# A change to a kernel

A Trainium2 kernel in Tile for eight cores. Each change is traced through the code before it is run; then its result is given, and at the end why.

## The inputs

From the reference program:

~~~python
kernel_name = 'mk_conv_preact_d1_conv_nchw256_r2_33fb9d'
_drawn_inputs = setup_float32
def setup_float32(seed: int=0):
    np.random.seed(seed)
    _w = jnp.asarray
    def _rec_inputs():
        import jax
        import jax.numpy as jnp
        _gk = jax.random.key(0)
        x = -0.0003929 + 0.9999 * jax.random.normal(jax.random.fold_in(_gk, 1), (32, 128, 32, 32), jnp.float32)
        return x
    x = _rec_inputs()
    def _L0_conv_setup():
        import jax, jax.numpy as jnp
        import numpy as np
        KERNEL = 3
        PAD = KERNEL // 2
        def cal_wfft_ortho(weight, n, cout, cin):
            nf = n // 2 + 1
            vfft = jnp.fft.rfft2(weight, s=(n, n), norm='ortho')
            vfft = jnp.transpose(vfft, (2, 3, 0, 1))
            vH = jnp.conj(jnp.swapaxes(vfft, -1, -2))
            wfft = vH @ vfft
            perturb_ratio = 1e-05
            eps = jnp.mean(jnp.diagonal(wfft, axis1=-2, axis2=-1), axis=-1) * perturb_ratio
            m = wfft.shape[-1]
            wfft = wfft + eps[..., None, None] * jnp.eye(m, dtype=wfft.dtype)
            N = vfft.shape[-2]
            I = jnp.eye(N, dtype=wfft.dtype)
            ortho = I - 2.0 * (vfft @ jnp.linalg.solve(wfft, vH))
            ortho = ortho[:, :, :cout, :cin]
            return ortho.reshape(n * nf, cout, cin)
        key = jax.random.key(0)
        k1, k2, k3 = jax.random.split(key, 3)
        B, C, H = (32, 128, 32)
        x = jax.random.normal(k1, (B, C, H, H), dtype=jnp.float32)
        weight = jax.random.normal(k2, (C, C - 1, KERNEL, KERNEL), dtype=jnp.float32) * 0.05
        bias = jax.random.normal(k3, (C,), dtype=jnp.float32) * 0.01
        return {'x': x, 'weight': weight, 'bias': bias}
    _L0_conv_all = _L0_conv_setup()
    _L0_conv_in = {k: v for k, v in _L0_conv_all.items() if k in ('weight', 'bias')}
    del _L0_conv_all
    return {'x': x, 'L0_conv_weight': _L0_conv_in['weight'], 'L0_conv_bias': _L0_conv_in['bias']}
def setup_float32(seed=0):
    import zlib
    import numpy as np
    out = dict(_drawn_inputs(seed))
    spreads = {}
    factors = {}
    for name, (base, spread) in spreads.items():
        noise = np.random.default_rng([zlib.crc32(name.encode()), seed]).standard_normal(out[name].shape)
        drawn = base * np.exp(spread * noise) if base else spread * noise
        out[name] = jnp.asarray(drawn.astype(out[name].dtype))
    for name, factor in factors.items():
        out[name] = (out[name] * factor).astype(out[name].dtype)
    return out
def setup_inputs():
    return {k: jnp.asarray(v).astype(jnp.bfloat16) for k, v in setup_float32(0).items()}
~~~

## The kernel

This version passes the check below. Parts that the changes do not touch are left out, as marked.

~~~python
import contextlib
import numpy as np
import ml_dtypes
import concourse.bass as bass
from concourse import mybir
from concourse.libnrt import (
    PhysicalAddress,
    get_dma_mask_from_physical,
    logical_to_physical_core_id,
)
from concourse.kernels.custom_comms.mesh import (
    tile_mesh_alltoall_device,
    tile_mesh_einops_device,
)
F32 = mybir.dt.float32
BF = mybir.dt.bfloat16
OP = mybir.AluOpType
ACT = mybir.ActivationFunctionType
AX = mybir.AxisListType
NF = 34
NS = 19
G = 4
NL = NS * G
GROUPS = [list(range(8))]
SCHED = {mybir.EngineType.PE, mybir.EngineType.Activation, mybir.EngineType.DVE}
def input_shard_spec():
    return {"x": (("core_a", "core_b", "hbm"), None, None, None)}
def _freqs():
    fr = []
    for kw in range(18):
        for kh in range(18 if kw in (0, 17) else NF):
            fr.append((kh, kw))
    return fr
# ... lines 34 to 80 left out
def kernel(tc, ins, outs):
# ... lines 82 to 87 left out
    inv_d = nc.inline_tensor(inv_np, name="t_inv")
# ... lines 89 to 95 left out
    J = np.zeros((32, 32))
    J[:16, 16:] = -np.eye(16)
    J[16:, :16] = np.eye(16)
    JT = np.kron(np.eye(4), J.T).astype(np.float32)
    jt_d = nc.inline_tensor(JT, name="t_jt")
    eye16 = np.concatenate([np.eye(16), np.zeros((16, 16))], 0)
    eye_np = np.ascontiguousarray(np.broadcast_to(np.tile(eye16, (4, 1))[:, None, :], (128, NS, 16))).astype(bf)
    eye_d = nc.inline_tensor(eye_np, name="t_eye")
    c_dram = nc.dram_tensor("c_scr", [128, 25, 128], F32)
    g_dram = nc.dram_tensor("g_scr", [8, 16, 2, G, NS, 32], BF)
    u_dram = nc.dram_tensor("u_scr", [128, 4096], BF)
    pid = nc.sync.partition_id()
    off = {}
    cur = 0
    def lay(name, size):
        nonlocal cur
        off[name] = cur
        cur += (size + 31) // 32 * 32
# ... lines 114 to 132 left out
    X = off["X"]
# ... lines 134 to 139 left out
    ):
        idb = cst.tile([128, 128], BF, name="idb")
        jt = cst.tile([128, 128], F32, name="jt")
        lane = cst.tile([58, 128], F32, name="lane")
        epst = cst.tile([13, 128], F32, name="epst")
        eps_f = cst.tile([128, 5], F32, name="eps_f")
        eye = cst.tile([128, NS, 16], BF, name="eye")
        def t(name, shape, dt, o):
            return pool.tile(shape, dt, name=name, tag="%s_%d" % (name, o), offset=o)
        def pc(shape, dt=F32, name="pc"):
            return pcr.tile(shape, dt, name=name, tag="pc")
        def pb(shape, dt=F32, name="pb"):
            return pbg.tile(shape, dt, name=name, tag="pb")
# ... lines 153 to 157 left out
        nid = cst.tile([128, 128], F32, name="nid")
# ... lines 159 to 168 left out
        SK = t("SK", [128, 25, 128], F32, off["Y0"] + 8192)
        dtmp = t("dtmp", [128, 13, 128], F32, off["Y0"] + 8192 + 12800)
        dg = cst.tile([128, 13], F32, name="dg")
        ones = cst.tile([128, 1], F32, name="ones")
# ... lines 173 to 175 left out
        for lo, hi in ((0, 8), (8, 13), (13, 21), (21, 25)):
# ... lines 177 to 195 left out
        trs = cst.tile([13, 1], F32, name="trs")
# ... lines 197 to 199 left out
        erow = cst.tile([1, 128], F32, name="erow")
# ... lines 201 to 207 left out
        nidb = cst.tile([128, 128], BF, name="nidb")
        nc.gpsimd.tensor_copy(nidb[:], nid[:])
        hidb = cst.tile([128, 128], BF, name="hidb")
        nc.gpsimd.tensor_scalar_mul(hidb[:], nid[:], -0.5)
        jtb = cst.tile([128, 128], BF, name="jtb")
        nc.gpsimd.tensor_copy(jtb[:], jt[:])
        side = []
        def acopy(out, in_):
            side.append(nc.scalar.copy(out, in_))
            return side[-1]
        def aneg(out, in_):
            side.append(nc.scalar.mul(out, in_, -1.0))
            return side[-1]
# ... lines 221 to 231 left out
        def load_C(k):
            Jk = 128 - 16 * k
            Ct[k] = C = t("C%d" % k, [58, 16, Jk], F32, off["YS0"] if k == 0 else off["C"] + (4096 if k == 5 else 0))
            i = slice(16 * k, 16 * k + 16)
            nc.scalar.dma_start(out=C[25:26], in_=id_f_d[i, 16 * k :].rearrange("(o i) j -> o i j", o=1))
            src = c_dram[i, :, 16 * k :]
            nc.sync.dma_start(out=C[0:25], in_=src.rearrange("i d j -> d i j"))
            return_ = nc.sync.dma_start(out=C[32:57], in_=src.rearrange("i d j -> d i j"))
            As[k] = t("At%d" % k, [128, Jk + 1, 32], F32, at_off[k])
            At[k] = As[k][:, 0:Jk, :]
            return return_
# ... lines 243 to 261 left out
        def flip_A(k, b):
            if b < 8 - k:
                nc.vector.transpose(As[k][:, 16 * b : 16 * b + 16, :], As[k][:, 16 * b + 1 : 16 * b + 17, :])
        def leaf_w():
            W = t("W", [128, 2, 16, 32], F32, off["W"])
            nc.gpsimd.memset(W[:, :, :, 16:32], 0.0)
            nc.gpsimd.memset(W[:, 0, :, :].rearrange("p i j -> p (i j)")[:, 16:512:33], 1.0)
            return W
        def bc(v, n, w):
            return v.to_broadcast([128, 2, n, w])
# ... lines 272 to 289 left out
        def planes(e, W, lo, hi):
            MP, tt = fin_["MP"], fin_["tt"]
            tb = tt[:, lo:hi].unsqueeze(2).to_broadcast([128, hi - lo, 16])
            for pl in (0, 1):
                e.tensor_mul(MP[:, lo:hi, pl, :], tb, W[:, 1 - pl, lo:hi, 16:32])
        def leaf(k, W):
            dt = F32 if k < 7 else BF
            fin_["dv"] = dv = t("dv", [128, 16], F32, off["small"])
            fin_["r"] = t("r", [128, 16], F32, off["small"] + 64)
            fin_["tt"] = t("tt", [128, 16], F32, off["small"] + 128)
            fin_["rr"] = t("rr", [128, 16], F32, off["small"] + 192)
            for p in range(16):
                n = 15 - p
                if p == R1:
                    fin_["MP"] = MP = t("MP", [128, 16, 4, 16], dt, off["T0"])
                    nc.scalar.activation(fin_["r"][:, 0:R1], dv[:, 0:R1], ACT.Sqrt, scale=-1.0)
                    list(newton(nc.gpsimd, W, 0, R1, k))
                    planes(nc.gpsimd, W, 0, R1)
# ... lines 308 to 311 left out
                w = 16
                T0 = t("T0", [128, 2, n, w], F32, off["T0"] if p < R1 else off["T0"] + 4096 + 0)
                T1 = t("T1", [128, 2, n, w], F32, off["T1"] if p < R1 else off["T0"] + 4096 + 640)
                T2 = t("T2", [128, 2, n, w], F32, off["T2"] if p < R1 else off["T0"] + 4096 + 1280)
                row = W[:, :, p, p + 1 : p + 1 + w].unsqueeze(2)
                cr = W[:, 0, p + 1 : 16, p].unsqueeze(2).to_broadcast([128, n, w])
                ci = bc(W[:, 1, p + 1 : 16, p].unsqueeze(1).unsqueeze(3), n, w)
                nc.vector.tensor_mul(T0[:, 0], row[:, 0].to_broadcast([128, n, w]), cr)
                nc.vector.reciprocal(dv[:, p : p + 1], W[:, 0, p, p : p + 1])
                nc.vector.tensor_mul(T1[:], bc(row, n, w), ci)
                nc.vector.tensor_mul(T0[:, 1], row[:, 1].to_broadcast([128, n, w]), cr)
                nc.vector.tensor_sub(T2[:, 0], T1[:, 1], T0[:, 0])
                nc.vector.scalar_tensor_tensor(out=T2[:, 1], in0=T0[:, 1], scalar=-1.0, in1=T1[:, 0], op0=OP.mult, op1=OP.subtract)
                for c in (0, 1):
                    sub = W[:, c, p + 1 : 16, p + 1 : p + 1 + w]
                    nc.vector.scalar_tensor_tensor(out=sub, in0=T2[:, c], scalar=dv[:, p : p + 1], in1=sub, op0=OP.mult, op1=OP.add)
            return dv
        def tr_M(Mtmp, blk, st, lo, hi):
            return nc.vector.transpose(
                Mtmp[:, 16 * blk + lo : 16 * blk + hi, :],
                fin_["MP"][:, lo:hi, st : st + 2, :].rearrange("p i c j -> p i (c j)"),
            )
        def finish(k, W, dv):
            MP = fin_["MP"]
            Mtmp = t("Mtmp", [128, 48, 32], F32 if k < 7 else BF, off["Mtmp"])
            nc.scalar.activation(fin_["r"][:, R1:], dv[:, R1:], ACT.Sqrt, scale=-1.0)
            st = newton(nc.vector, W, R1, 16, k)
            with tc.issue_after(fin_["end"].ins):
                tr_M(Mtmp, 2, 0, 0, R1)
            next(st)
# ... lines 342 to 346 left out
            tr_M(Mtmp, 2, 0, R1, 16)
            return Mtmp, tr_M(Mtmp, 1, 1, R1, 16)
        MTbd = t("MTbd", [128, NS, G, 32], F32, off["MTbd"])
        MTb = t("MTb", [128, NS, G, 32], BF, off["MTb"])
        nc.gpsimd.memset(MTbd[:], 0.0)
        nc.gpsimd.memset(MTb[:].rearrange("p s q c -> p (s q c)").bitcast(F32), 0.0)
        AM = t("AM", [128, G, NS, 16], F32, off["AM"])
        nc.gpsimd.memset(AM[:], 0.0)
        def spread_M(Mtmp, dst, e):
            for g in range(G):
                src = Mtmp[32 * g : 32 * g + 32, 16:48, 0:NS].rearrange("p c s -> p s c")
                (nc.gpsimd.tensor_copy if g == 3 else e)(dst[32 * g : 32 * g + 32, :, g, :], src)
        Y, YS, YSb, Z = {}, {}, {}, {}
        psS = pss.tile([128, 16, 32], F32, name="psS", tag="psS")
        def chunks(k):
            return [c for c in range(2) if k > 4 * c]
        def alloc_chunk(c):
            if c == 0:
                Y[0] = t("Y0", [128, G, NS, 112], F32, off["Y0"])
            else:
                Y[1] = t("Y1", [128, G, NS, 48], F32, X + 16768)
            for g in range(G):
                nc.gpsimd.memset(Y[c][:, g], 0.0)
        def ycols(c, k, k1=8):
            b = 16 + 64 * c
            return slice(16 * k - b, 16 * k1 - b)
        def rounds(N):
            nb, s0, res = 512 // N, 0, []
            while s0 < NS:
                m = min(2 * nb, NS - s0)
                h = (m + 1) // 2
                res.append((s0, h, m - h))
                s0 += m
            return res
        def views(ps, s0, h, h2, N):
            if h == h2:
                return [(ps[:, 0:2, 0 : h * N].rearrange("p b (s j) -> p b s j", j=N), s0, s0 + 2 * h)]
            res = [(ps[:, 0:1, 0 : h * N].rearrange("p b (s j) -> p b s j", j=N), s0, s0 + h)]
            if h2:
                res.append((ps[:, 1:2, 0 : h2 * N].rearrange("p b (s j) -> p b s j", j=N), s0 + h, s0 + h + h2))
            return res
        def bank(ps, s0, h, h2, N):
            for b, lo, m in ((0, s0, h), (1, s0 + h, h2)):
                if m:
                    yield lo, lo + m, ps[:, b, 0 : m * N].rearrange("p (s j) -> p s j", j=N)
        thirds = [(0, 8), (8, 16), (16, 19)]
        def turn(c, k, ps, s0, s1, e):
            nc.tensor.matmul(ps[:], lhsT=jt[:], rhs=Y[c][:, :, s0:s1, ycols(c, k, k + 1)], start=True, stop=True)
            return e(YS[c][:, :, s0:s1, 1, :], ps[:])
        def prep_YS(k):
            for c in chunks(k):
                YS[c] = t("YS%d" % c, [128, G, NS, 2, 16], F32, off["YS%d" % c])
                if k == 4 * c + 1:
                    nc.gpsimd.memset(YS[c][:], 0.0)
                    continue
                fin_["prep"] = nc.gpsimd.tensor_copy(YS[c][:, :, :, 0, :], Y[c][:, :, :, ycols(c, k, k + 1)])
                for s0, s1 in thirds:
                    turn(c, k, pc([128, G, s1 - s0, 16]), s0, s1, acopy)
        def keep_warm(n, v):
            for _ in range(n):
                nc.tensor.matmul(
                    psS[:, :, 0:NS],
                    lhsT=idb[:],
                    rhs=v.bitcast(BF)[:, 1:2].unsqueeze(2).to_broadcast([128, 16, NS]),
                    start=True,
                    stop=True,
                )
        def last_pe():
            return next(i for i in reversed(nc.cur_bb.bb.instructions) if i.engine == mybir.EngineType.PE)
        def crit(k, Mtmp):
            c = k // 4
            P = slice(32 * (k % 4), 32 * (k % 4) + 32)
            last = {}
            quarters = [list(range(q, NS, 4)) for q in range(G)]
            def factor_mm(ps, cols):
                for tq in range(5):
                    for q in range(G):
                        s = 4 * tq + q
                        if s < NS:
                            nc.tensor.matmul(
                                ps[q // 2][32 * q : 32 * q + 32, tq],
                                lhsT=Mtmp[:, cols, s],
                                rhs=AM[:, :, s, :],
                                start=True,
                                stop=True,
                                tile_position=(0, 32 * q),
                            )
            def evac(v, q, ps):
                m = len(quarters[q])
                return (nc.scalar.copy if q >= 2 else nc.vector.tensor_copy)(
                    YS[c][P, :, q::4, v, :], ps[q // 2][32 * q : 32 * q + 32, 0:m].rearrange("p t g j -> p g t j")
                )
            if k >= 5:
# ... lines 440 to 443 left out
                keep_warm(3, fin_["MP"][:, 15, 3, 0:1])
            psM = [pc([128, 5, G, 16], name="psm") for _ in range(2)]
            factor_mm(psM, slice(16, 48))
            tr_M(Mtmp, 0, 2, 0, 16)
            flips = ([(k + 1, b) for b in range(7 - k)] if k < 4 else []) + ([(k + 2, b) for b in range(6 - k)] if 3 <= k < 6 else [])
            flips = flips[::-1]
            def flip(n):
                for _ in range(min(n, len(flips))):
                    flip_A(*flips.pop())
            flip(1)
            psJ = pb([128, 2, 512], name="psj")
            psJ = [psJ[:, h, 0 : 5 * G * 16].rearrange("p (t g j) -> p t g j", t=5, g=G) for h in range(2)]
            factor_mm(psJ, slice(0, 32))
            for q in (0, 2, 1, 3):
                evac(0, q, psM)
            ns = NS if k else 32
            nc.tensor.matmul(psS[:, :, 0:ns], lhsT=nid[:], rhs=At[k + 1][:, 0:16, 0:ns], start=True, stop=False)
            for q in (0, 2, 1, 3):
                i = evac(1, q, psJ)
            last["act"] = i
            flip(3)
            for q in (0, 2, 1, 3):
                for s in quarters[q]:
                    for g in range(G):
                        last["pe"] = nc.tensor.matmul(
                            psS[32 * g : 32 * g + 32, :, s],
                            lhsT=YS[c][:, g, s],
                            rhs=YS[c][:, g, s, 0, :],
                            start=False,
                            stop=s == 15,
                            tile_position=(0, 32 * g),
                        )
            flip(9)
            W = leaf_w()
            nc.vector.transpose(W[:, :, :, 0:16].rearrange("p c i j -> p j (c i)"), psS[:])
            return W, last
        def cast_YS(k):
            for cc in chunks(k):
                YSb[cc] = t("YSb%d" % cc, [128, G, NS, 32], BF, off["YSb%d" % cc])
                nc.gpsimd.tensor_copy(YSb[cc][:], YS[cc][:].rearrange("p g s c i -> p g s (c i)"))
        def seed_T(k):
            if k % 4:
                c = k // 4
                P = slice(32 * (k % 4), 32 * (k % 4) + 32)
                nc.gpsimd.tensor_copy(
                    YSb[c][P].rearrange("p g s i -> p (g s) i"),
                    nidb[P, P].unsqueeze(1).to_broadcast([32, NL, 32]),
                )
                for g in range(G):
                    nc.gpsimd.tensor_copy(Z[c][P, g, :, 32:64], Gk[32 * g : 32 * g + 32, k])
        def rest_Y(k, Mtmp):
            Jr = 128 - 16 * (k + 2)
            c = k // 4
            P = slice(32 * (k % 4), 32 * (k % 4) + 32)
            for s0, h, h2 in rounds(Jr):
                ps = pb([128, 2, 512], name="psy")
                for lo, hi, v in bank(ps, s0, h, h2, Jr):
                    for s in range(lo, hi):
                        for g in range(G):
                            nc.tensor.matmul(
                                v[32 * g : 32 * g + 32, s - lo, :],
                                lhsT=MTbd[:, s, g, :],
                                rhs=At[k][:, 32:, s],
                                start=True,
                                stop=True,
                                tile_position=(0, 32 * g),
                            )
                for v, lo, hi in views(ps, s0, h, h2, Jr):
                    for g in range(G):
                        nb = v.shape[1]
                        acopy(
                            Y[c][P, g, lo:hi, ycols(c, k + 2)].rearrange("p (b s) j -> p b s j", b=nb),
                            v[32 * g : 32 * g + 32],
                        )
        def rest_S(k):
            schur(k + 1, k // 4, 1)
            for g in range(G):
                Pg = slice(32 * g, 32 * g + 32)
                nc.gpsimd.tensor_copy(AM[Pg, g], At[k + 1][Pg, 16:32, 0:NS].rearrange("p j s -> p s j"))
        def schur(m, cc, b0):
            N = 128 - 16 * (m + b0)
            j = slice(16 * b0, 128 - 16 * m)
            for s0, h, h2 in rounds(N):
                ps = pb([128, 2, 512], name="pss")
                for lo, hi, v in bank(ps, s0, h, h2, N):
                    nc.tensor.matmul(v, lhsT=nid[:], rhs=At[m][:, j, lo:hi].rearrange("p j s -> p s j"), start=True, stop=False)
                    for s in range(lo, hi):
                        for g in range(G):
                            nc.tensor.matmul(
                                v[32 * g : 32 * g + 32, s - lo, :],
                                lhsT=YS[cc][:, g, s],
                                rhs=Y[cc][:, g, s, ycols(cc, m + b0)],
                                start=False,
                                stop=s == hi - 1,
                                tile_position=(0, 32 * g),
                            )
                for v, lo, hi in views(ps, s0, h, h2, N):
                    aneg(At[m][:, j, lo:hi].rearrange("p j (b s) -> p b s j", b=v.shape[1]), v)
        Tts = {}
        def aux_T(k):
            N = 32 + 16 * k
            c = k // 4
            if k % 4 == 0:
                wd = 128 if c == 0 else 192
                Z[c] = t("Z%d" % c, [128, G, NS, wd], BF, off["Z0"] if c == 0 else X + 31360)
                for g in range(G):
                    for s0, s1 in ((0, 10), (10, NS)):
                        nc.gpsimd.memset(Z[c][:, g, s0:s1].rearrange("p s j -> p (s j)").bitcast(F32), 0.0)
            Tts[k] = Tt = t("Tt", [128, NS, N + 16], BF, off["Tt"])
            nc.gpsimd.tensor_copy(Tt[:, :, N : N + 16], eye[:])
            if k == 0:
                nc.gpsimd.tensor_copy(Tt[:, :, 0:32], Gk[:, 0])
            else:
                ch = chunks(k)[::-1]
                for s0, h, h2 in rounds(N):
                    ps = pb([128, 2, 512], name="pst")
                    for lo, hi, v in bank(ps, s0, h, h2, N):
                        for s in range(lo, hi):
                            for ci, cc in enumerate(ch):
                                n = min(N, 96) if cc == 0 else N
                                for g in range(G):
                                    nc.tensor.matmul(
                                        v[32 * g : 32 * g + 32, s - lo, 0:n],
                                        lhsT=YSb[cc][:, g, s, :],
                                        rhs=Z[cc][:, g, s, 32 : 32 + n],
                                        start=ci == 0,
                                        stop=ci == len(ch) - 1 and k != 4,
                                        tile_position=(0, 32 * g),
                                    )
                            if k == 4:
                                nc.tensor.matmul(v[:, s - lo, 0:32], lhsT=nidb[:], rhs=Gk[:, k, s], start=False, stop=True)
                    for v, lo, hi in views(ps, s0, h, h2, N):
                        aneg(Tt[:, lo:hi, 0:N].rearrange("p (b s) j -> p b s j", b=v.shape[1]), v)
        def aux_Z(k, Mtmp):
            Tt = Tts[k]
            c = k // 4
            P = slice(32 * (k % 4), 32 * (k % 4) + 32)
            N2 = 48 + 16 * k
            for s0, h, h2 in rounds(N2):
                ps = pb([128, 2, 512], name="psz")
                for lo, hi, v in bank(ps, s0, h, h2, N2):
                    for s in range(lo, hi):
                        nc.tensor.matmul(v[:, s - lo, :], lhsT=MTb[:, s].rearrange("p q c -> p (q c)"), rhs=Tt[:, s, :], start=True, stop=True)
                for v, lo, hi in views(ps, s0, h, h2, N2):
                    for g in range(G):
                        acopy(
                            Z[c][P, g, lo:hi, 32 : 32 + N2].rearrange("p (b s) j -> p b s j", b=v.shape[1]),
                            v[32 * g : 32 * g + 32],
                        )
            if k in (3, 6):
                K = 128 if k == 3 else 96
                for s0 in range(0, NS, 4):
                    s1 = min(NS, s0 + 4)
                    ps = pc([128, G, s1 - s0, 32])
                    nc.tensor.matmul(ps[0:K], lhsT=jtb[0:K, 0:K], rhs=Z[c][0:K, :, s0:s1, 32:64], start=True, stop=True)
                    acopy(Z[c][0:K, :, s0:s1, 0:32], ps[0:K])
        nc.sync.dma_start(out=c_dram[0:16, :, :], in_=SK[0:16])
        ld = load_C(0)
        with tc.issue_after(ld.ins):
            ridge = nc.sync.dma_start(out=lane[25:26, :], in_=erow[:])
        with tc.issue_after(ridge.ins):
            bulk = nc.sync.dma_start(out=c_dram[16:128, :, :], in_=SK[16:128])
        W = leaf_w()
        ps = pb([128, 2, 512], name="psw")[:, :, 0:256].rearrange("p v (i j) -> p v i j", j=16)
        for v, r in ((0, slice(0, 26)), (1, slice(32, 57))):
            nc.tensor.matmul(ps[:, v], lhsT=lane[r], rhs=Ct[0][r, :, 0:16], start=True, stop=True, tile_position=(32 * v, 0))
        nc.vector.tensor_scalar_mul(W[:, :, :, 0:16], ps, -1.0)
        mmA = gen_A(0)
        for b in range(1, 8):
            flip_A(0, b)
        for g in range(G):
            Pg = slice(32 * g, 32 * g + 32)
            nc.scalar.copy(AM[Pg, g], At[0][Pg, 16:32, 0:NS].rearrange("p j s -> p s j"))
        alloc_chunk(0)
        M = {0: finish(0, W, leaf(0, W))[0]}
# ... lines 619 to 622 left out
        bsb = cst.tile([128, 1], BF, name="bsb")
        nc.scalar.dma_start(out=bsb[:], in_=bias[:].rearrange("(c o) -> c o", o=1))
        Ef = t("Ef", [128, 8, 8, 2, NL], BF, off["Z0"])
        with tc.issue_after(bulk.ins):
            nc.sync.dma_start(out=Ef[:], in_=fwd_d[:, :, :, :, :])
        st = cst.tile([128, 4, 2], F32, name="st")
        bst = cst.tile([128, 2, nc.vector.BN_STATS_DIM], F32, name="bst")
        mv = cst.tile([128, 4, 2], F32, name="mv")
        m2 = cst.tile([128, 4], F32, name="m2")
# ... lines 632 to 637 left out
        nc.vector.tensor_add(st[:, :, 1], mv[:, :, 1], m2[:])
        gps = pc([128, 4, 2])
        nc.tensor.matmul(gps[:], lhsT=grp[:], rhs=st[:], start=True, stop=True)
        gm = cst.tile([128, 4], F32, name="gm")
        gv = cst.tile([128, 4], F32, name="gv")
        rs = cst.tile([128, 4], F32, name="rs")
        gb_ = cst.tile([128, 4], F32, name="gb_")
        s1 = cst.tile([128, 4], F32, name="s1")
        b1 = cst.tile([128, 4], F32, name="b1")
# ... lines 647 to 653 left out
        nc.vector.tensor_scalar(s1[:], rs[:], -1.0, 1.0, op0=OP.mult, op1=OP.add)
        nc.vector.scalar_tensor_tensor(out=b1[:], in0=gb_[:], scalar=-1.0, in1=bsb[:].to_broadcast([128, 4]), op0=OP.mult, op1=OP.add)
        gbf = t("gbf", [128, 4, 1024], BF, off["Gk"])
        for b in range(4):
            nc.gpsimd.tensor_scalar(gbf[:, b, :], xb[:, b, :], rs[:, b : b + 1], gb_[:, b : b + 1], op0=OP.mult, op1=OP.add)
        u0 = t("u0", [128, 4, 1024], BF, off["YS1"])
        for b in range(4):
            nc.gpsimd.tensor_scalar(u0[:, b, :], xb[:, b, :], s1[:, b : b + 1], b1[:, b : b + 1], op0=OP.mult, op1=OP.add)
        u1 = t("u1", [128, 4, 2, 512], BF, X + 30976)
        for b in range(4):
            nc.gpsimd.tensor_add(u1[:, b, 0], u0[:, b, 0:512], u0[:, b, 1023:511:-1])
            nc.gpsimd.tensor_sub(u1[:, b, 1], u0[:, b, 0:512], u0[:, b, 1023:511:-1])
        with tc.issue_after(mmA.ins):
            gT = t("gT", [128, 8, 4, 128], BF, X + 39168)
            for b in range(4):
                for h in range(2):
                    ps = pc([128, 4, 128], BF)
                    for j in range(4):
                        sc = 4 * h + j
                        nc.tensor.transpose(ps[:, j, :], gbf[:, b, 128 * sc : 128 * sc + 128], idb[:])
                    nc.scalar.copy(gT[:, 4 * h : 4 * h + 4, b, :], ps[:])
            Gh = t("Gh", [128, 8, 2 * NL, 4], BF, X + 47360)
            for b in range(4):
                for r0 in range(0, 8, 3):
                    rn = min(3, 8 - r0)
                    ps = pc([128, rn, 2 * NL])
                    for sc in range(8):
                        nc.tensor.matmul(
# ... lines 682 to 686 left out
                        )
                    nc.scalar.copy(Gh[:, r0 : r0 + rn, :, b], ps[:])
        Gr = t("Gr", [128, 8, 2 * NL * 4], BF, off["Z0"])
        tile_mesh_alltoall_device(
            tc, Gr[:], Gh[:].rearrange("p r f b -> p r (f b)"), replica_groups=GROUPS
        )
        Go = t("Go", [128, 2 * NL, 8, 4], BF, off["YS1"])
        nc.gpsimd.tensor_copy(Go[:, 0:56], Gr[:, :, 0:224].rearrange("p r (f b) -> p f r b", b=4))
        nc.scalar.copy(Go[:, 56:], Gr[:, :, 224:].rearrange("p r (f b) -> p f r b", b=4))
        for k in range(8):
            nc.sync.dma_start(
                out=g_dram[k].rearrange("i c g s b -> i (c g s b)"),
                in_=Go[16 * k : 16 * k + 16].rearrange("p f r b -> p (f r b)"),
            )
        Gk = t("Gk", [128, 8, NS, 32], BF, off["Gk"])
        for g in range(G):
            for c in range(2):
                ldG = nc.sync.dma_start(
                    out=Gk[32 * g + 16 * c : 32 * g + 16 * c + 16],
                    in_=g_dram[:, :, c, g, :, :].rearrange("k i s b -> i k s b"),
                )
        with tc.issue_after(load_C(1).ins):
            nc.sync.dma_start(out=u_dram[:, :], in_=u1[:].rearrange("p b c s -> p (b c s)"))
        gen_A(1)
        prep_YS(1)
        pes = []
        for k in range(7):
            if k == 4:
                alloc_chunk(1)
            with contextlib.ExitStack() as st_:
                if fin is not None:
                    st_.enter_context(tc.issue_after(fin.ins))
                for i in pes if k >= 5 else []:
                    st_.enter_context(tc.issue_after(i))
                st_.enter_context(tc.manual_schedule(engines=SCHED))
                W, last = crit(k, M[k])
            dv = leaf(k + 1, W)
            side.clear()
            pes.clear()
            ms = {0: [2], 1: [3], 2: [4, 5], 3: [6], 4: [7]}.get(k, [])
            with tc.issue_after(last["pe"].ins), tc.issue_after(last["act"].ins):
                for m in ms:
                    with tc.issue_after(ldG.ins):
                        load_C(m)
                if k < 6:
                    spread_M(M[k], MTbd, acopy)
                if k == 1:
                    aux_Z(0, M[0])
                    pes.append(last_pe())
                spread_M(M[k], MTb, nc.gpsimd.tensor_copy)
                aux_T(k)
                pes.append(last_pe())
                if k < 6:
                    rest_Y(k, M[k])
                    pes.append(last_pe())
                cast_YS(k + 1)
                if k < 6:
                    rest_S(k)
                    pes.append(last_pe())
                    prep_YS(k + 2)
                    pes.append(last_pe())
                with tc.issue_after(fin_["prep"].ins) if k < 6 else contextlib.nullcontext():
                    seed_T(k + 1)
                    pes.append(last_pe())
                if 3 <= k < 6:
                    schur(k + 2, 0, 0)
                for m in ms:
                    gen_A(m)
                    pes.append(last_pe())
            with contextlib.ExitStack() as st_:
                for i in side[-6:]:
                    st_.enter_context(tc.issue_after(i.ins))
                M[k + 1], fin = finish(k + 1, W, dv)
            if k:
                with tc.issue_after(last["pe"].ins), tc.issue_after(last["act"].ins):
                    aux_Z(k, M[k])
                    pes.append(last_pe())
        aux_T(7)
        Tt = Tts[7]
        TJ = t("TJ", [128, NS, 64], BF, off["C"])
        nc.gpsimd.tensor_copy(TJ[:, :, 32:64], Tt[:, :, 0:32])
        for s0, s1 in ((0, 10), (10, NS)):
            ps = pc([128, s1 - s0, 32], name="pj")
            nc.tensor.matmul(ps[:], lhsT=jtb[:], rhs=Tt[:, s0:s1, 0:32], start=True, stop=True)
            acopy(TJ[:, s0:s1, 0:32], ps[:])
        Pp = t("Pp", [128, G, NS, 64], BF, off["Y0"] + 10240)
        for g0 in (0, 2):
            for s0, s1 in thirds:
                ps = pb([128, 2, 8, 64], name="psx")
                for s in range(s0, s1):
                    for g in (g0, g0 + 1):
                        lo, hi = ps[0:64, g - g0, s - s0, :], ps[64:128, g - g0, s - s0, :]
                        nc.tensor.matmul(lo, lhsT=Z[1][0:96, g, s, 64:128], rhs=Z[1][0:96, g, s, 0:64], start=True, stop=False, tile_position=(0, 0))
                        nc.tensor.matmul(hi, lhsT=Z[1][0:96, g, s, 128:192], rhs=Z[1][0:96, g, s, 0:64], start=True, stop=True, tile_position=(0, 64))
                        nc.tensor.matmul(lo, lhsT=Z[0][:, g, s, 64:128], rhs=Z[0][:, g, s, 0:64], start=False, stop=True, tile_position=(0, 0))
                acopy(Pp[:, g0 : g0 + 2, s0:s1], ps[:, :, 0 : s1 - s0])
        MH = t("MH", [128, NS, G, 32], BF, off["MTbd"])
        with tc.issue_after(last["pe"].ins):
            nc.gpsimd.memset(MH[:].rearrange("p s q c -> p (s q c)").bitcast(F32), 0.0)
        for g in range(G):
            src = M[7][32 * g : 32 * g + 32, 16:48, 0:NS].rearrange("p c s -> p s c")
            (nc.scalar.copy, nc.vector.tensor_copy)[g % 2](MTb[32 * g : 32 * g + 32, :, g, :], src)
        MQ = t("MQ", [128, 16, 3, 16], BF, off["AM"])
        Mc = t("Mc", [128, 32, 32], BF, off["MTbd"] + 4864)
        tb = fin_["tt"][:].unsqueeze(1).to_broadcast([128, 16, 16])
        for pl, c, sg in ((2, 1, 1.0), (1, 0, 1.0), (0, 1, -1.0)):
            nc.vector.scalar_tensor_tensor(
                out=MQ[:, :, pl, :], in0=tb, scalar=sg, in1=W[:, c, :, 16:32].rearrange("p i j -> p j i"), op0=OP.mult, op1=OP.mult
            )
        for st_ in (0, 1):
            nc.vector.transpose(
                Mc[:, 16 - 16 * st_ : 32 - 16 * st_, :], MQ[:, :, st_ : st_ + 2, :].rearrange("p j c i -> p j (c i)")
            )
        for g in range(G):
            src = Mc[32 * g : 32 * g + 32, :, 0:NS].rearrange("p c s -> p s c")
            (nc.gpsimd.tensor_copy if g == 3 else nc.vector.tensor_copy)(MH[32 * g : 32 * g + 32, :, g, :], src)
        def lanes_mm(name, L, R, o):
            D = t(name, [128, NS, 64], BF, o)
            for ti, (s0, s1) in enumerate(thirds):
                ps = pc([128, s1 - s0, 64], name="psq")
                for s in range(s0, s1):
                    nc.tensor.matmul(ps[:, s - s0], lhsT=L[:, s].rearrange("p q c -> p (q c)"), rhs=R[:, s], start=True, stop=True)
                (nc.vector.tensor_copy if ti == 1 else nc.scalar.copy)(D[:, s0:s1], ps[:])
            return D
        Zp = lanes_mm("Zp", MTb, TJ, off["C"] + 2432)
        Q = lanes_mm("Q", MH, Zp, off["T0"] + 2048)
        Einv = t("Einv", [128, 2, 5, 512], BF, off["Y0"])
        nc.sync.dma_start(out=Einv[:], in_=inv_d[:, :, :, :])
        u1 = t("u1", [128, 4, 2, 512], BF, X + 19456)
        nc.sync.dma_start(out=u1[:].rearrange("p b c s -> p (b c s)"), in_=u_dram[:, :])
        Xs = t("Xs", [128, 32, 2 * NL], BF, X)
        for g0 in (0, 2):
            for s0, s1 in thirds:
                n = s1 - s0
                ps = pb([128, 2, 8, 64], name="psx")
                for g in (g0, g0 + 1):
                    nc.tensor.matmul(ps[:, g - g0, 0:n], lhsT=idb[:], rhs=Pp[:, g, s0:s1], start=True, stop=False)
                for s in range(s0, s1):
                    for g in (g0, g0 + 1):
                        P = slice(32 * g, 32 * g + 32)
                        for h in (0, 64):
                            nc.tensor.matmul(
                                ps[h : h + 64, g - g0, s - s0, :],
                                lhsT=Tt[P, s, 32 + h : 96 + h],
                                rhs=Q[P, s, :],
                                start=False,
                                stop=s == s1 - 1,
                                tile_position=(32 * g, h),
                            )
                for g in (g0, g0 + 1):
                    f0 = g * NS + s0
                    (nc.vector.tensor_copy if g % 2 else nc.scalar.copy)(
                        Xs[:, :, 2 * f0 : 2 * (f0 + n)].rearrange("p b (f c) -> p f c b", c=2),
                        ps[:, g - g0, 0:n, :].rearrange("p f (c b) -> p f c b", c=2),
                    )
        Xr = t("Xr", [128, 4, 16 * NL], BF, X + 9728)
        tile_mesh_einops_device(
            tc,
            Xr[:].rearrange("p b (r f) -> p b r f", r=8),
            Xs[:].rearrange("p (r b) f -> p r b f", r=8),
            rearrange="R p S b f -> S p b R f",
            replica_groups=GROUPS,
        )
        Xt = t("Xt", [128, 4, 2, 5, 128], BF, off["Y0"] + 20480)
        ob = t("ob", [128, 4, 1024], BF, X + 27648)
        def turn_X(b):
            for c in range(2):
                for q0, q1 in ((0, 4), (4, 5)):
                    kn = 128 if q0 == 0 else 96
                    ps = pc([128, 4, 128], BF, name="pst")
                    for q in range(q0, q1):
                        src = Xr[:, b, c + 256 * q : 256 * q + 2 * kn : 2]
                        nc.tensor.transpose(ps[0:kn, q - q0, :], src, idb[:])
                    o, i = Xt[0:kn, b, c, q0:q1], ps[0:kn, 0 : q1 - q0, :]
                    e = eps_f[0:kn, q0:q1].unsqueeze(2).to_broadcast([kn, q1 - q0, 128])
                    if q0:
                        nc.scalar.activation(o, i, ACT.Copy, scale=eps_f[0:kn, 4:5])
                    else:
                        nc.vector.tensor_mul(o, i, e)
        turn_X(0)
        for b in range(4):
            ps = pb([128, 2, 512], name="pso")
            for c in (0, 1):
                for q in range(5):
                    kn = 128 if q < 4 else 96
                    nc.tensor.matmul(ps[:, c, :], lhsT=Xt[0:kn, b, c, q, :], rhs=Einv[0:kn, c, q, :], start=q == 0, stop=False)
                nc.tensor.matmul(ps[:, c, :], lhsT=hidb[:], rhs=u1[:, b, 1 - c, :], start=False, stop=True)
                if c == 0:
                    od = t("od", [128, 512], F32, X + 35840 + 2048 * (b % 2))
                    nc.scalar.copy(od[:], ps[:, 0, :])
            nc.vector.tensor_add(ob[:, b, 0:512], ps[:, 1, :], od[:])
            nc.vector.tensor_sub(ob[:, b, 1023:511:-1], ps[:, 1, :], od[:])
            if b < 3:
                turn_X(b + 1)
        ev = t("ev", [128, 8, 4, 1024], BF, off["YS0"])
        ov = out[:, :, :, :].rearrange("(r b) c h w -> b c r (h w)", b=4)
        with tc.collective(replica_groups=GROUPS, shared_outs=[ev[:]], sems=4) as cc:
            for arm in tc.SwitchCoreId([mybir.EngineType.Pool, mybir.EngineType.SP], n=256):
                rank = arm.logical % 8
                root = arm.logical - rank
                phys = [logical_to_physical_core_id(root + r, arm.node_id_4, trn_type="TRN2") for r in range(8)]
                masks = [get_dma_mask_from_physical(p, phys[0]) for p in phys]
                if rank:
                    to = PhysicalAddress.from_phys(phys[0], node_id=arm.node_id_4)
                    for b in range(4):
                        cc.remote_dma(
                            ev[:, rank, b],
                            ob[:, b],
                            remote_sem=cc.sems[b],
                            pid=to.pnc,
                            routing_id=to.rid,
                            dma_engine_mask=masks[rank],
                        )
                else:
                    cc.wait_entry_barrier(synchronizes=[ev[:]])
                    arrivals = sum(bin(m).count("1") for m in masks[1:])
                    for b in range(4):
                        nc.sync.dma_start(out=ov[b, :, 0], in_=ob[:, b])
                        cc.wait_inc(cc.sems[b], arrivals, acquire=[ev[:, 1:8, b]])
                        nc.sync.dma_start(out=ov[b, :, 1:8], in_=ev[:, 1:8, b])
~~~

## The check

Each version is built for the chip and then run in the instruction-level simulator with its race detector on. The run must end, and the outputs must be finite and agree with the reference within bounds. A version can fail by a data race, a semaphore race, a deadlock, NaN or inf, wrong values, a read of memory that it has not written, or a refusal by the build. The simulator fills memory that was never written with NaN and refuses most reads of bytes that still belong to an earlier tile. Tile gives a tile its slot at its first write; tiles of one tag take their slots in the order in which the code first writes them, while other ready work may be reordered; a deadlock over slots is found when the kernel is built. The race detector takes semaphore waits and drains, with what follows from them, as order. Queue order serves between TensorE's matmuls and transposes, except in the row-tile case below; on another engine it does not order a compute instruction's write after an earlier compute instruction's read, whatever the distance. It also counts as data races, when nothing orders them, two engines on one PSUM bank and 32-partition quadrant, reads included; two matmuls from different row tiles of one tiling mode into one bank and quadrant; and two Pool instructions in which different Q7 cores both read or both write the same 16 partitions, the cores being counted from each operand's start partition. A wait on an engine's compute instruction covers its earlier compute instructions. Most reads of SBUF or PSUM bytes last written under another tensor's name are refused, padding included.

## Change 1, to the kernel above

~~~diff
--- before.py
+++ after.py
@@ -761,6 +761,14 @@
                 with tc.issue_after(last["pe"].ins), tc.issue_after(last["act"].ins):
                     aux_Z(k, M[k])
                     pes.append(last_pe())
+        Einv = t("Einv", [128, 2, 5, 512], BF, off["Y0"])
+        nc.sync.dma_start(out=Einv[:], in_=inv_d[:, :, :, :])
+        u1 = t("u1", [128, 4, 2, 512], BF, X + 19456)
+        nc.sync.dma_start(out=u1[:].rearrange("p b c s -> p (b c s)"), in_=u_dram[:, :])
+        for c in range(2):
+            for q in range(5):
+                kn = 128 if q < 4 else 96
+                nc.gpsimd.tensor_scalar_mul(Einv[0:kn, c, q, :], Einv[0:kn, c, q, :], eps_f[0:kn, q : q + 1])
         aux_T(7)
         Tt = Tts[7]
         TJ = t("TJ", [128, NS, 64], BF, off["C"])
@@ -810,10 +818,6 @@
             return D
         Zp = lanes_mm("Zp", MTb, TJ, off["C"] + 2432)
         Q = lanes_mm("Q", MH, Zp, off["T0"] + 2048)
-        Einv = t("Einv", [128, 2, 5, 512], BF, off["Y0"])
-        nc.sync.dma_start(out=Einv[:], in_=inv_d[:, :, :, :])
-        u1 = t("u1", [128, 4, 2, 512], BF, X + 19456)
-        nc.sync.dma_start(out=u1[:].rearrange("p b c s -> p (b c s)"), in_=u_dram[:, :])
         Xs = t("Xs", [128, 32, 2 * NL], BF, X)
         for g0 in (0, 2):
             for s0, s1 in thirds:
@@ -840,47 +844,60 @@
                         ps[:, g - g0, 0:n, :].rearrange("p f (c b) -> p f c b", c=2),
                     )
         Xr = t("Xr", [128, 4, 16 * NL], BF, X + 9728)
-        tile_mesh_einops_device(
-            tc,
-            Xr[:].rearrange("p b (r f) -> p b r f", r=8),
-            Xs[:].rearrange("p (r b) f -> p r b f", r=8),
-            rearrange="R p S b f -> S p b R f",
-            replica_groups=GROUPS,
-        )
+        XB = ((0, 1), (1, 4))
+        with tc.collective(replica_groups=GROUPS, shared_outs=[Xr[:]], sems=2) as cc:
+            incs = [
+                cc.remote_dma_broadcast_einops(
+                    Xr[:, b0:b1].rearrange("p b (r f) -> p b r f", r=8),
+                    Xs[:].rearrange("p (r b) f -> p r b f", r=8)[:, :, b0:b1],
+                    remote_sem=cc.sems[i],
+                    rearrange="R p S b f -> S p b R f",
+                )
+                for i, (b0, b1) in enumerate(XB)
+            ]
+            for i, (b0, b1) in enumerate(XB):
+                cc.wait_inc(cc.sems[i], incs[i], acquire=[Xr[:, b0:b1]])
         Xt = t("Xt", [128, 4, 2, 5, 128], BF, off["Y0"] + 20480)
         ob = t("ob", [128, 4, 1024], BF, X + 27648)
         def turn_X(b):
-            for c in range(2):
-                for q0, q1 in ((0, 4), (4, 5)):
-                    kn = 128 if q0 == 0 else 96
-                    ps = pc([128, 4, 128], BF, name="pst")
-                    for q in range(q0, q1):
-                        src = Xr[:, b, c + 256 * q : 256 * q + 2 * kn : 2]
-                        nc.tensor.transpose(ps[0:kn, q - q0, :], src, idb[:])
-                    o, i = Xt[0:kn, b, c, q0:q1], ps[0:kn, 0 : q1 - q0, :]
-                    e = eps_f[0:kn, q0:q1].unsqueeze(2).to_broadcast([kn, q1 - q0, 128])
-                    if q0:
-                        nc.scalar.activation(o, i, ACT.Copy, scale=eps_f[0:kn, 4:5])
-                    else:
-                        nc.vector.tensor_mul(o, i, e)
+            for n, (c, q0, q1) in enumerate(
+                [(0, 0, 2), (0, 2, 4), (0, 4, 5), (1, 4, 5), (1, 0, 2), (1, 2, 4)]
+                if b == 0
+                else [(0, 0, 4), (1, 0, 4), (1, 4, 5), (0, 4, 5)]
+            ):
+                kn = 128 if q0 < 4 else 96
+                ps = pc([128, 4, 128], BF, name="pst")
+                for q in range(q0, q1):
+                    src = Xr[:, b, c + 256 * q : 256 * q + 2 * kn : 2]
+                    nc.tensor.transpose(ps[0:kn, q - q0, :], src, idb[:])
+                (nc.scalar.copy if n % 2 else nc.vector.tensor_copy)(Xt[0:kn, b, c, q0:q1], ps[0:kn, 0 : q1 - q0, :])
+        parts = [(0, 256, 512), (0, 0, 256), (1, 0, 512), (2, 0, 512), (3, 0, 512)]
         turn_X(0)
-        for b in range(4):
+        for b, lo, hi in parts:
             ps = pb([128, 2, 512], name="pso")
+            w = hi - lo
             for c in (0, 1):
                 for q in range(5):
                     kn = 128 if q < 4 else 96
-                    nc.tensor.matmul(ps[:, c, :], lhsT=Xt[0:kn, b, c, q, :], rhs=Einv[0:kn, c, q, :], start=q == 0, stop=False)
-                nc.tensor.matmul(ps[:, c, :], lhsT=hidb[:], rhs=u1[:, b, 1 - c, :], start=False, stop=True)
+                    nc.tensor.matmul(ps[:, c, 0:w], lhsT=Xt[0:kn, b, c, q, :], rhs=Einv[0:kn, c, q, lo:hi], start=q == 0, stop=False)
+                nc.tensor.matmul(ps[:, c, 0:w], lhsT=hidb[:], rhs=u1[:, b, 1 - c, lo:hi], start=False, stop=True)
                 if c == 0:
-                    od = t("od", [128, 512], F32, X + 35840 + 2048 * (b % 2))
-                    nc.scalar.copy(od[:], ps[:, 0, :])
-            nc.vector.tensor_add(ob[:, b, 0:512], ps[:, 1, :], od[:])
-            nc.vector.tensor_sub(ob[:, b, 1023:511:-1], ps[:, 1, :], od[:])
-            if b < 3:
+                    od = t("od", [128, 512], F32, X + 35840 + 2048 * ((b + lo // 256) % 2))
+                    nc.scalar.copy(od[:, 0:w], ps[:, 0, 0:w])
+            nc.vector.tensor_add(ob[:, b, lo:hi], ps[:, 1, 0:w], od[:, 0:w])
+            nc.vector.tensor_sub(ob[:, b, 1023 - lo : 1023 - hi : -1], ps[:, 1, 0:w], od[:, 0:w])
+            if b < 3 and lo == 0:
                 turn_X(b + 1)
+        def cut(v, n):
+            b, lo, hi = parts[n]
+            if hi - lo == 512:
+                return v
+            w = v.rearrange("p r (q f) -> p r q f", q=4) if len(v.shape) == 3 else v.rearrange("p (q f) -> p q f", q=4)
+            pick = slice(1, 3) if lo else slice(0, 4, 3)
+            return w[:, :, pick, :] if len(v.shape) == 3 else w[:, pick, :]
         ev = t("ev", [128, 8, 4, 1024], BF, off["YS0"])
         ov = out[:, :, :, :].rearrange("(r b) c h w -> b c r (h w)", b=4)
-        with tc.collective(replica_groups=GROUPS, shared_outs=[ev[:]], sems=4) as cc:
+        with tc.collective(replica_groups=GROUPS, shared_outs=[ev[:]], sems=5) as cc:
             for arm in tc.SwitchCoreId([mybir.EngineType.Pool, mybir.EngineType.SP], n=256):
                 rank = arm.logical % 8
                 root = arm.logical - rank
@@ -888,11 +905,11 @@
                 masks = [get_dma_mask_from_physical(p, phys[0]) for p in phys]
                 if rank:
                     to = PhysicalAddress.from_phys(phys[0], node_id=arm.node_id_4)
-                    for b in range(4):
+                    for n, (b, _, _) in enumerate(parts):
                         cc.remote_dma(
-                            ev[:, rank, b],
-                            ob[:, b],
-                            remote_sem=cc.sems[b],
+                            cut(ev[:, rank, b], n),
+                            cut(ob[:, b], n),
+                            remote_sem=cc.sems[n],
                             pid=to.pnc,
                             routing_id=to.rid,
                             dma_engine_mask=masks[rank],
@@ -900,7 +917,8 @@
                 else:
                     cc.wait_entry_barrier(synchronizes=[ev[:]])
                     arrivals = sum(bin(m).count("1") for m in masks[1:])
-                    for b in range(4):
-                        nc.sync.dma_start(out=ov[b, :, 0], in_=ob[:, b])
-                        cc.wait_inc(cc.sems[b], arrivals, acquire=[ev[:, 1:8, b]])
-                        nc.sync.dma_start(out=ov[b, :, 1:8], in_=ev[:, 1:8, b])
+                    for n, (b, _, _) in enumerate(parts):
+                        if n != 1:
+                            nc.sync.dma_start(out=ov[b, :, 0], in_=ob[:, b])
+                        cc.wait_inc(cc.sems[n], arrivals, acquire=[cut(ev[:, 1:8, b], n)])
+                        nc.sync.dma_start(out=cut(ov[b, :, 1:8], n), in_=cut(ev[:, 1:8, b], n))
~~~

### Trace

**Step 1. The diff, hunk by hunk.**
- Hunk 1: the `Einv` load (Y0, 10240 bytes) and `u1` load (X+19456, 8192 bytes) move ahead of `aux_T(7)`; ten Pool multiplies scale `Einv` in place by `eps_f`.
- Hunk 2: the old loads go.
- Hunk 3: the mesh einops helper becomes an open collective with two sends and two semaphores over `Xr[:, 0:1]` and `Xr[:, 1:4]`.
- Hunk 4: `turn_X` evacuates with plain copies; image 0 uses six `pc` tiles, the others four.
- Hunk 5: the output loop runs over five `parts`, image 0 in two halves; `od` slots and reversed slices change.
- Hunk 6: `cut`, five semaphores, five sends and waits.

**Step 2. Does `Einv` land on live Y0 bytes?** `Y[0]` is 4·19·112·4 = 34048 bytes at Y0. Its readers are `schur(k + 1, k // 4, 1)` for k below 4, `schur(k + 2, 0, 0)` under `3 <= k < 6`, and `prep_YS(k + 2)` under `k < 6`. The last trip that reads it is k=5: `schur(7,0,0)` and `prep_YS(7)`. Trip 6 reads only YS, YSb and Z. Every access therefore stands earlier in the code than the new DMA, so the release it needs cannot depend on it. After the move, `Pp` starts at Y0+10240, exactly where `Einv` ends, and takes 4·19·64·2 = 9728, to 19968; `Xt` starts at 20480. They are disjoint, so no overlap and no slot cycle follow.

**Step 3. Does `u1` collide now that it lives longer?** It spans X+19456 to X+27648. `Y[1]` spans X+16768 to X+31360 and is last used at k=5. `Z[1]`, still read by `Pp`, begins at X+31360. `Xs` ends at X+9728, `Xr` runs from there to X+19456, and `ob` begins at X+27648. None meets `u1`. The At offsets are left out, but no At tile is used after `crit(6)` in the printed lines. `u_dram` was written before the loop from the earlier `u1`, and Tile tracks the DRAM write against this read.

**Step 4. Are the ten Pool multiplies legal and right?** Operands are SBUF bf16 with an fp32 `[kn,1]` scalar, the same form as the `gbf` instructions. Pool touches no PSUM here. All operands start at partition 0, so each core keeps its own partitions. Each multiply touches its own `(c, q)` row after the DMA has written it, and Tile puts that wait. The slices of `eps_f` read are rows 0:128 of columns 0 to 3 and rows 0:96 of column 4, the very cells that the removed lines read. How they were filled is in the omitted lines.

Is the arithmetic equal? Before, `Xt` rows p of chunk q were multiplied by `eps_f[p,q]`, then contracted over p with `Einv[p,c,q,:]`. The factor depends only on the contracted index and is shared by both c, so it may sit on either operand. Rounding changes slightly: one bf16 rounding on `Einv` replaces the one on the scaled `Xt`. The `u1` term through `hidb` was never scaled and is not now. Rows 96:128 of q=4 stay unscaled but the matmul takes `Einv[0:kn]` with kn=96. This closes.

**Step 5. Are the two exchanges complete and ordered?** The `Xs` view is [128, 8, 4, 152], since 2·NL = 152 and 32 = 8·4; the slices are [128,8,1,152] and [128,8,3,152]. The destination views are [128,1,8,152] and [128,3,8,152]. Together they cover b 0 to 3 once. Semaphore 0 waits `incs[0]` and acquires image 0; semaphore 1 waits `incs[1]` and acquires images 1 to 3. Each semaphore has one send per source core, so one send's early completions cannot fill the other's count; the Trainium skill's page on DMA warns of exactly that sharing, and it is avoided.

Could a peer write `Xr` before this core has freed its bytes? No `wait_entry_barrier` is printed here, while the rank-0 arm below has one; but that arm sends nothing, and the sending arms there carry no explicit wait either. `shared_outs=[Xr[:]]` names the region. That sends carry the barrier is builder behaviour, not visible, and remains a residual doubt rather than a finding.

**Step 6. `turn_X`.** For b=0 the list is (0,0:2), (0,2:4), (0,4:5), (1,4:5), (1,0:2), (1,2:4): all ten (c,q). For other b, (0,0:4), (1,0:4), (1,4:5), (0,4:5): also all ten. With q=4, c=1: `1025:1216:2` gives 96 columns, and row width is 16·76 = 1216. Each `pc` tile has one evacuating engine, so no PSUM bank meets two readers. The copy reads exactly the written `ps[0:kn, 0:q1-q0]`. Bf16 PSUM reads are allowed for VectorE and ScalarE.

**Step 7. The output loop.**
- First trip (0,256,512): w=256; bank 0 takes c=0, bank 1 takes c=1, each group started at q=0 and ended by `hidb`. `od` slot is (0+1)%2 = 1. `ob` gets 256:512 and `1023-256 : 1023-512 : -1`, that is 767 down to 512, 256 columns.
- Second (0,0,256): `od` slot 0; 0:256 and 1023 down to 768; then `turn_X(1)`.
- Middle (1,0,512): slot 1; 0:512 and 1023 down to 512; `turn_X(2)`.
- Last (3,0,512): slot 1, no turn.

Does ScalarE reading bank 0 meet PE? PE is then on bank 1. VectorE takes one PSUM input and one SBUF input. `od` is read only in 0:w, which was just written. `Xt` of each image is written before its trip. This holds.

**Step 8. `cut`.** For n=0, quarters 1 and 2: columns 256 to 767, the ones part 0 produced. For n=1, `slice(0,4,3)` picks quarters 0 and 3: 0:256 and 768:1024. Two-dimensional operands become [128,2,256]; `ev[:, 1:8, b]` and `ov[b, :, 1:8]` become [128,7,2,256]. Source and destination shapes agree in every DMA, and SBUF partitions stay in dim 0.

**Step 9. Semaphores and stores on rank 0.** Each of `cc.sems[0..4]` gets one send from each of seven ranks, and `arrivals` sums their mask bits. The partition dimension remains 128, so the split over engines has no new cause to change. Rank 0's own image is stored for n=0, 2, 3, 4, so b=0..3 once; the n=0 store reads all of `ob[:, 0]`, which both halves have written earlier in code, and Tile waits for both. While `ev` part 0 is read, part 1 may arrive: its bytes lie in the other quarters, so they do not conflict. The union of both covers `ev[:, 1:8, 0]`.

**Step 10. Weighing.** No printed line gives a collision, an unwritten read or a wrong slice. The riskiest new access is the early `Einv` write over Y0, closed by the `k < 6` guard on the last readers of `Y[0]`. The residual doubt is the hand-written exchange, whose entry ordering rests on `tc.collective`. The forecast is that the version passes.

Verdict before the run: it passes the check (chance of passing: 83 in 100).

### Result

The version was refused by the build.

~~~text
AssertionError: expected contiguous dims after the partition dim: ap=[[4096, 128], [768, 2], [1, 256]]
~~~

## Trying a fix

The message refuses an access pattern whose dims after the partition dim leave a gap. A row of 4096 elements is `ob`, [128, 4, 1024]; a row of `ev` has 32768. The pair [768, 2], [1, 256] is quarters 0 and 3, picked by `slice(0, 4, 3)`, so this is `cut(ob[:, b], n)` at n=1, the source of `cc.remote_dma`. At n=0 quarters 1 and 2 give [256, 2], [1, 256], one run of 512, and full images give one of 1024. The change set this off by sending both outer quarters at once; `cut(ev[:, rank, b], n)` has the same gap. A repair must send contiguous runs and count them all. Two sends for n=1 on its own semaphore, with a doubled count, keep the layout and the split.

~~~diff
--- before.py
+++ after.py
@@ -906,13 +906,14 @@
                 if rank:
                     to = PhysicalAddress.from_phys(phys[0], node_id=arm.node_id_4)
-                    for n, (b, _, _) in enumerate(parts):
-                        cc.remote_dma(
-                            cut(ev[:, rank, b], n),
-                            cut(ob[:, b], n),
-                            remote_sem=cc.sems[n],
-                            pid=to.pnc,
-                            routing_id=to.rid,
-                            dma_engine_mask=masks[rank],
-                        )
+                    for n, (b, lo, hi) in enumerate(parts):
+                        for c0, c1 in ((0, 256), (768, 1024)) if n == 1 else ((lo, 1024 - lo),):
+                            cc.remote_dma(
+                                ev[:, rank, b, c0:c1],
+                                ob[:, b, c0:c1],
+                                remote_sem=cc.sems[n],
+                                pid=to.pnc,
+                                routing_id=to.rid,
+                                dma_engine_mask=masks[rank],
+                            )
                 else:
                     cc.wait_entry_barrier(synchronizes=[ev[:]])
@@ -921,4 +922,4 @@
                         if n != 1:
                             nc.sync.dma_start(out=ov[b, :, 0], in_=ob[:, b])
-                        cc.wait_inc(cc.sems[n], arrivals, acquire=[cut(ev[:, 1:8, b], n)])
+                        cc.wait_inc(cc.sems[n], 2 * arrivals if n == 1 else arrivals, acquire=[cut(ev[:, 1:8, b], n)])
                         nc.sync.dma_start(out=cut(ov[b, :, 1:8], n), in_=cut(ev[:, 1:8, b], n))
~~~

Every send is now one run per partition: 256:768, then 0:256 and 768:1024, then whole images. Each of seven ranks sends twice on `cc.sems[1]`, and rank 0 waits for twice `arrivals`, so only the full sum releases the store. No space is added. What may still show is a second refusal, of the gapped view in `acquire=` or in the local store, or a fault of the open exchange over `Xr`. These doubts are moderate, so a pass is likelier than not. Chance of passing: 72 in 100.

The patched version was refused by the build.

~~~text
ValueError: Unable to balance aps with more than 3 dims for APs out and ev_6546 with shapes [128, 7, 2, 256] and [128, 7, 2, 256]; aps [[1024, 128], [524288, 7], [768, 2], [1, 256]] and [[32768, 128], [4096, 7], [768, 2], [1, 256]]
Generated at kernel.py:925
ant_traceback:   File "test.py", line 546, in test_kernel
_ret = kernel(tc, ins, outs)
File "kernel.py", line 925, in kernel
nc.sync.dma_start(out=cut(ov[b, :, 1:8], n), in_=cut(ev[:, 1:8, b], n))
[cut]
~~~

### A second try, on top of the first

The first fault is gone: the arms build their sends, and the build now stops at a store that it hid, in rank 0's arm. The message is whole: `out` has [1024, 128], [524288, 7], [768, 2], [1, 256], and `ev` has [32768, 128], [4096, 7], [768, 2], [1, 256]. Those are the two arguments of `nc.sync.dma_start(out=cut(ov[b, :, 1:8], n), in_=cut(ev[:, 1:8, b], n))` at n=1. Partition, rank, quarter and column make four dims, and three can be balanced. At n=0 the step 256 over runs of 256 folds away, leaving three; a step of 768 cannot fold. Step 8 compared shapes only. A repair can store each run of columns by its own DMA, both after the same wait. That gives [128, 7, 256] twice.

~~~diff
--- before.py
+++ after.py
@@ -919,7 +919,8 @@
                     cc.wait_entry_barrier(synchronizes=[ev[:]])
                     arrivals = sum(bin(m).count("1") for m in masks[1:])
-                    for n, (b, _, _) in enumerate(parts):
+                    for n, (b, lo, hi) in enumerate(parts):
                         if n != 1:
                             nc.sync.dma_start(out=ov[b, :, 0], in_=ob[:, b])
                         cc.wait_inc(cc.sems[n], 2 * arrivals if n == 1 else arrivals, acquire=[cut(ev[:, 1:8, b], n)])
-                        nc.sync.dma_start(out=cut(ov[b, :, 1:8], n), in_=cut(ev[:, 1:8, b], n))
+                        for c0, c1 in ((0, 256), (768, 1024)) if n == 1 else ((lo, 1024 - lo),):
+                            nc.sync.dma_start(out=ov[b, :, 1:8, c0:c1], in_=ev[:, 1:8, b, c0:c1])
~~~

Each store now has partition, rank and one run of columns: 256:768 at n=0, 0:256 and 768:1024 at n=1, and 0:1024 afterwards. Every column is stored once, and both stores of n=1 read bytes that its wait acquires. The gapped view in `acquire=` was already accepted before line 925 was reached. The remaining risk is the simulator run, which no version has reached: the open exchange, the early `Einv` and the doubled count. A pass stays likelier. Chance of passing: 77 in 100.

The patched version passed the check.

The run confirms both splits and the doubled count for the check; no chip ran the patched version. The patch cures both refusals and keeps the change, at one more send per sending rank and one more store; the gapped `acquire=` view may stay. "The message is whole" is false: it ends in `[cut]`. "which no version has reached" is false: the kernel before the change passed. "Step 8 compared shapes only" is false: it also worked out the columns and placed the partitions.

## Why change 1 failed

Two rules decide the case, and both come from the builder's messages. An SBUF operand of `cc.remote_dma` must be contiguous after its partition dim. The two sides of a plain `dma_start` must balance within three dims, the partition dim included.

Before the change, whole images protected both places. The send took `ob[:, b]`, one run of 1024. The store took `ev[:, 1:8, b]`, which is partition, rank and one run. A view with gaps reached both through the new `cut`.

On a chip. The build refuses this version, so no program exists and nothing reaches a chip.

The trace in hindsight. Step 8 went wrong. It worked out that `slice(0,4,3)` picks quarters 0 and 3, then closed on "Source and destination shapes agree in every DMA, and SBUF partitions stay in dim 0". Equal shapes say nothing of strides or of how many dims remain once steps fold, so the send and the store were both left open.

The printed code showed that the operands of `cc.remote_dma` before the change, `ev[:, rank, b]` and `ob[:, b]`, were single runs of 1024, and that n=1 was the first piece with a gap. That was the cue to treat contiguity as an open question; the rules themselves appear only in the messages.

Step 9 counts the failing version's sends rightly, one per sending core on each of five semaphores; the patched version has two for n=1 and doubles that count. Step 10 is false with step 8: it forecast a pass and named the early `Einv` write as the riskiest access. Step 1 numbers six hunks where the diff prints five; its items 3 to 5 and `cut` are one hunk. Step 2's "Trip 6 reads only YS, YSb and Z" is false: `crit(6)` also reads `At[7]` and `AM`, and `seed_T(7)` reads `Gk`; none of these is `Y[0]`, so its conclusion stands. Step 5 speaks of semaphores that wait; as called here, `cc.wait_inc` only declares a count, and later accesses to the buffers in `acquire=` wait for it.

To carry over. When a change cuts the operand of `cc.remote_dma` or of a `dma_start` into pieces, write out step and count of each dimension for every piece and fold those that merge. Each SBUF operand of `cc.remote_dma` must be left with one run after the partitions, a plain DMA with at most three dims. Matching shapes do not show this.
